# A change to a kernel

A Trainium2 kernel in raw Bass for eight cores. Each change is traced through the code before it is run; then its result is given, and at the end why.

## The inputs

The reference program's inputs, by name, type and shape, before any split over the cores:

~~~text
L0_attn_x: float32 [2, 1024, 128]
L0_attn_qkv_w: float32 [128, 384]
L0_attn_qkv_b: float32 [384]
L0_attn_w1w: float32 [128, 64]
L0_attn_w2w: float32 [128, 64]
L0_attn_r1w: float32 [128, 64]
L0_attn_r2w: float32 [128, 64]
L0_attn_memv_w: float32 [128, 128]
L0_attn_memv_b: float32 [128]
L0_attn_memg_w: float32 [128, 16]
L0_attn_memg_b: float32 [16]
L0_attn_mem_scale: float32 [16]
L0_attn_out_w: float32 [128, 128]
L0_attn_out_b: float32 [128]
L0_ffn_Wg: float32 [128, 8]
L0_ffn_W1: float32 [8, 128, 512]
L0_ffn_b1: float32 [8, 512]
L0_ffn_W2: float32 [8, 512, 128]
L0_ffn_b2: float32 [8, 128]
L1_attn_q_w: float32 [128, 128]
L1_attn_q_b: float32 [128]
L1_attn_k_w: float32 [128, 128]
L1_attn_k_b: float32 [128]
L1_attn_v_w: float32 [128, 128]
L1_attn_v_b: float32 [128]
L1_attn_o_w: float32 [128, 128]
L1_attn_o_b: float32 [128]
L1_ffn_ln1_g: float32 [128]
L1_ffn_ln1_b: float32 [128]
L1_ffn_Wqkv: float32 [128, 384]
L1_ffn_bqkv: float32 [384]
L1_ffn_Wo: float32 [128, 128]
L1_ffn_bo: float32 [128]
L1_ffn_ln2_g: float32 [128]
L1_ffn_ln2_b: float32 [128]
L1_ffn_gate_w: float32 [128, 8]
L1_ffn_W1: float32 [8, 128, 512]
L1_ffn_b1: float32 [8, 512]
L1_ffn_W2: float32 [8, 512, 128]
L1_ffn_b2: float32 [8, 128]
L1_ffn_rW1: float32 [128, 512]
L1_ffn_rb1: float32 [512]
L1_ffn_rW2: float32 [512, 128]
L1_ffn_rb2: float32 [128]
L1_ffn_coef_w: float32 [128, 2]
L1_ffn_coef_b: float32 [2]
~~~

## The kernel

This version passes the check below. Parts that the changes do not touch are left out, as marked.

~~~python
from contextlib import ExitStack
import numpy as np
import concourse.bass as bass
from concourse import mybir
ALU = mybir.AluOpType
ACT = mybir.ActivationFunctionType
AX_X = mybir.AxisListType.X
F32 = mybir.dt.float32
BF16 = mybir.dt.bfloat16
F32R = mybir.dt.float32r
P = 128
BATCH, SEQ, DIM = 2, 1024, 128
TB = SEQ // P
NT = BATCH * TB
HEADS, DH = 16, DIM // 16
# ... lines 16 to 27 left out
PARTS = 3
# ... lines 29 to 35 left out
SCALE = float(DH) ** -0.5
EPS = 1e-5
LINE = 6
PHI = LINE * (LINE + 1) // 2
CHUNKS = 3
CH = HEADS * PHI // CHUNKS
DECAY = 0.99
PAIRS = [(0, 1), (0, 2), (0, 3), (1, 2), (1, 3), (2, 3)]
WARM = 96
GATHER = QUAD
GATHERED = 2 * (DH + 1)
LOGITS1 = EXPERTS + 2
CONST_COLS = {"ident": P, "quarter": SHARES, "rank": EXPERTS, "pair_sum": CHUNKS * HEADS, "gather": GATHER,
              "gather_window": 2 * GATHER}
MASK_COLS = {"ident": P, "before": P, "ones": P, "own_first": P, "foreign_first": P, "later_key": P, "later_query": P,
             "window_keys": SPAN, "window_queries": WQ}
VEC = {"f0_b1": 0, "f1_b1": 32, "rb1": 64, "a0_b": 68, "f1_b": 71, "ln1_g": 74, "ln1_b": 75, "ln2_g": 76,
       "ln2_b": 77, "a1_qb": 78, "a1_kb": 79}
TOK = {"v": (0, DIM), "lines": (DIM, 3 * 4 * HEADS), "mem": (DIM + 3 * 4 * HEADS, DIM + HEADS)}
TOK_W = 2 * DIM + 3 * 4 * HEADS + HEADS
MEM_W = DIM + HEADS
GROUPS = [(1, 3, 0), (2, 2, 3), (3, 1, 5)]
PLACE = [0, 3, 5, 1, 4, 2]
def quads(tiles):
    return [tiles[at:at + 4] for at in range(0, len(tiles), 4)]
def offsets(cols):
    out, at = {}, 0
    for name, n in cols.items():
        out[name] = (at, n)
        at += n
    return out, at
RING = 3
BUFFERS = 4
LAG = 2
PT_RING = 4
LINE_STEPS = 12
MEM_START, MEM_STEP = 3.7, 0.73
BANKED = ("max", "scores", "rows", "mem_write", "mem_read", "mem_sums")
class Mode:
    def __init__(self, kind):
        self.kind = kind
        self.batches = BATCH if kind == "causal" else 1
        self.jobs = self.batches * HEADS // 2
        self.key_tiles = range(self.batches * TB)
        self.normed = range(QUARTER.stop) if kind == "quarter" else self.key_tiles
        self.out_tiles = QUARTER if kind == "quarter" else self.key_tiles
        self.TQ = QT if kind == "quarter" else TB
        self.QW = self.TQ * P
        self.projections = []
        for b in range(self.batches):
            if kind == "quarter":
                self.projections.append((0, 1, 0, self.QW, True))
            else:
                self.projections += [(0, b, at, BLK, at + BLK == SEQ) for at in range(0, SEQ, BLK)]
            self.projections += [(1, b, at, BLK, at + BLK == SEQ) for at in range(0, SEQ, BLK)]
        per = BLK // P
        if kind == "quarter":
            self.chunks = [[(kt + m, 0, QT, m * self.QW) for m in range(BLK // self.QW)] for kt in range(0, TB, BLK // self.QW)]
            self.units = [(t, at, BLK) for t in range(QT) for at in range(0, SEQ, BLK)]
        elif kind == "full":
            self.chunks = [[(kt, q, per, 0)] for kt in range(TB) for q in range(0, TB, per)]
            self.units = [(t, at, BLK) for t in range(TB) for at in range(0, SEQ, BLK)]
        elif kind == "causal":
            tiles = [(kt, q) for a in range(TB // 2 + 1) for kt in ([a] if a in (0, TB // 2) else [a, TB - a]) for q in range(kt, TB)]
            self.chunks = []
            for at in range(0, len(tiles), per):
                pieces = []
                for m, (kt, q) in enumerate(tiles[at:at + per]):
                    if pieces and pieces[-1][0] == kt:
                        pieces[-1][2] += 1
                    else:
                        pieces.append([kt, q, 1, m * P])
                self.chunks.append(pieces)
            self.units = [(t, at * P, w * P) for t, at, w in (
                (3, 0, 4), (4, 4, 1), (4, 0, 4), (5, 0, 4), (0, 0, 1), (6, 0, 4),
                (7, 0, 4), (1, 0, 2), (6, 4, 3), (7, 4, 4), (5, 4, 2), (2, 0, 3))]
        else:
            self.chunks = [[], []]
            self.units = [(t, 0, SPAN) for t in range(0, TB, 2)]
        self.H, self.U = len(self.chunks), len(self.units)
        self.stored_from = 1 if kind in ("window", "quarter") else self.jobs
# ... lines 117 to 122 stand in the diff
            timed.append((at, rank, len(timed), event))
        last = self.jobs * self.H - 1
        for i in range(last + 1 + LAG + 1):
            j, c = divmod(i, self.H)
            at = i / self.H
            if i <= last:
                if c == 0:
                    put(at, 0, "job", j, 0)
                put(at, 0, "scores", j, c)
            v = i - LAG
            if v > 0 and v % self.H == 0:
                put(at, 0, "gather", v // self.H - 1, 0)
            if 0 <= v <= last:
                put(at, 0, "values", *divmod(v, self.H))
                if v % self.H == self.H - 1:
# ... lines 138 to 148 stand in the diff
            for at, what in ((2.4, "norms"), (2.5, "roots"), (2.7, "rnorms")):
                put(at, 2, what, 0, 0)
            for t in range(NT):
                for m, what in enumerate(("mem_write", "mem_read", "mem_sums")):
                    put(MEM_START + MEM_STEP * (t + m / 3), 0, what, t, 0)
        return self.with_norms([event for *_, event in sorted(timed)])
    def with_norms(self, events):
        out, due = [], []
        last = max(m for m, e in enumerate(events) if e[0] == "max")
        for m, e in enumerate(events):
            out.append(e)
            if e[0] == "max":
                out += due
                due = []
            elif e[0] == "gather":
                (due if m < last else out).append(("norm",) + e[1:])
        return out + due
class Count:
    v = s = a = g = o = p = u = xn = xt = coef = coefT = picks = vp = aot = jobs = xs = projections = first = splits = 0
    parts = stored = s_in = step = var = std = gate = gexp = bias1 = slot = 0
    def __init__(self):
        self.w, self.w2, self.loads, self.rows = [0, 0], [0, 0], [0] * BUFFERS, [0, 0]
def build(nc, d, out):
    co, nconst = offsets(CONST_COLS)
    mo, nmask = offsets(MASK_COLS)
    CAUSAL, FULL, WINDOW, SHARE = (Mode(kind) for kind in ("causal", "full", "window", "quarter"))
    with ExitStack() as ctx:
        q_dram = nc.dram_tensor("q_stack_dram", (HEADS, ROWS, SEQ), BF16, kind="Internal").ap()
        k_dram = nc.dram_tensor("k_stack_dram", (HEADS, ROWS, PADDED), BF16, kind="Internal").ap()
        def sb(name, shape, dt=F32):
            return ctx.enter_context(nc.sbuf_tensor(name, shape, dt))
        def ps(name, shape):
            return ctx.enter_context(nc.psum_tensor(name, shape, F32))
        def sem(name):
            return ctx.enter_context(nc.semaphore(name))
        X = sb("X", [P, NT, DIM])
        LX = sb("LX", [P, NT, DIM])
        XN = sb("XN", [P, NT, DIM])
        XT = sb("XT", [P, BATCH, PADDED])
        stats = sb("stats", [P, NT, 6])
        mv = sb("mv", [P, NT, 2])
        spread = sb("spread", [P, NT, 2])
        rstd = sb("rstd", [P, NT, 2])
        const = sb("const", [P, nconst])
        nhalf = nmask - mo["later_key"][0]
        nmask = mo["later_key"][0]
        masks = sb("masks", [P, nmask], BF16)
        mask_in = LX[:, :, :].rearrange("p t c -> p (t c)")[:, 0:nmask]
        assert nmask <= 1536
        halves = sb("halves", [P, 2, P + nhalf], BF16)
        vec_rows = sb("vec_rows", [P, P])
        vec = sb("vec", [P, P])
        b2_0 = sb("b2_0", [WARM, DIM])
        b2_1 = sb("b2_1", [WARM, DIM])
        def C(name):
            return const[:, co[name][0]:co[name][0] + co[name][1]]
        def M(name):
            return masks[:, mo[name][0]:mo[name][0] + mo[name][1]]
        ident, identb = C("ident"), M("ident")
        quad_cols = ident.rearrange("p (q r) -> p q r", q=4)[:, :, 0:DH + 1]
        def selected(hh, s):
            return halves[STACK * hh:STACK * (hh + 1), s, 0:P]
        def half_mask(hh, s, name):
            at = P + mo[name][0] - mo["later_key"][0]
            return halves[STACK * hh:STACK * (hh + 1), s, at:at + mo[name][1]]
        a0_qk = sb("a0_qk", [P, 2 * DIM])
        a0_out = sb("a0_out", [P, DIM])
        a0_tok = sb("a0_tok", [P, TOK_W])
        w1_line = sb("w1_line", [P, 4 * HEADS])
        out_bias = sb("out_bias", [P, 3, DIM])
        mem_bias = sb("mem_bias", [P, MEM_W])
        a1_vb = sb("a1_vb", [P, DIM])
        vb_wide = sb("vb_wide", [P, 2, P])
        in_window = sb("in_window", [P, 2])
        gate_w = sb("gate_w", [P, EXPERTS + WARM])
        f0_gate, f1_gate = gate_w[:, 0:EXPERTS], gate_w[:, EXPERTS:2 * EXPERTS]
        coef_w = gate_w[:, 2 * EXPERTS:2 * EXPERTS + 2]
        f1_qkv = sb("f1_qkv", [P, 3 * DIM])
        f1_out = sb("f1_out", [P, DIM])
        LX_all = LX[:, :, :].rearrange("p t c -> p (t c)")
# ... lines 229 to 459 left out
        def _(sp):
# ... lines 461 to 487 left out
            def stacks(mode):
                def copy(j, which):
                    k = j % BUFFERS
                    parts, groups, _, dst, _, src, w = held(mode, which, j)
                    for hh in range(2):
                        at = (2 * j + hh) % HEADS * DH
                        for (part, count), (row, copies) in zip(groups, GROUP_ROWS):
                            into = dst[k][STACK * hh + row:STACK * hh + row + copies * DH, 0:w]
                            rows = parts[at:at + DH, part:part + count, src, 0:w]
                            if count < copies:
                                rows = rows.broadcast_to([DH, copies, w])
                            sp.dma_start(into, rows).then_inc(stack_in[k], 16)
# ... lines 500 to 524 left out
                for what, j, x in mode.schedule():
                    if what == "rows":
                        n.rows[j % 2] += 2
                        sp.wait_ge(rows_ready, n.a + j + 1)
                        rows = PARTS * mode.TQ
                        for hh in range(2):
                            at = STACK * hh + ROWS
                            sp.dma_start(QS[j % BUFFERS][at:at + PARTS, 0:mode.QW].rearrange("m (t q) -> m t q", q=P),
                                         max_rows[j % 2][rows * hh:rows * (hh + 1), :]).then_inc(rows_in[j % 2], 16)
# ... lines 534 to 544 left out
                for k in range(2):
                    sp.wait_ge(rows_in[k], 16 * n.rows[k])
# ... lines 547 to 563 left out
        def _(pool):
# ... lines 565 to 656 left out
            def attention(mode):
# ... lines 658 to 662 left out
                for what, j, _ in mode.schedule():
                    if what == "lines":
                        memory_step(j)
                    elif what == "split":
# ... lines 667 to 689 left out
        def _(pe):
# ... lines 691 to 734 left out
                        pe.matmul(bank[:, 0:len(tiles) * EXPERTS], M("before"),
                                  tiles_of(pick, tiles).rearrange("p t e -> p (t e)"),
                                  start=True, stop=False, skip_group_check=True)
# ... lines 738 to 790 left out
            def experts(layer, tiles):
# ... lines 792 to 795 left out
                for m, (e, b) in enumerate(units):
# ... lines 797 to 806 left out
                    side = SIDE(layer, tiles).get(m)
# ... lines 808 to 890 left out
            def stacked(k, rows, pair):
                return [(QS[k][STACK * hh:STACK * hh + rows], KS[k][STACK * hh:STACK * hh + rows], pair[:, hh]) for hh in range(2)]
# ... lines 893 to 971 left out
            def attention(mode):
# ... lines 973 to 976 left out
                for what, j, x in mode.schedule():
                    k = j % BUFFERS
                    if what == "scores":
                        at = n.g + H * j + x
                        if x == 0:
                            n.rows[j % 2] += 2
                            pe.wait_ge(rows_in[j % 2], 16 * n.rows[j % 2])
# ... lines 984 to 1002 left out
                    elif what == "rows":
                        pe.wait_ge(negparts_ready, n.splits + j + 1)
                        m, pair = slot_bank()
                        rows = 2 * PARTS * mode.TQ
                        pe.transpose(pair[0:rows, 0].bitcast(BF16)[:, 0:P], negparts[:, 0:rows], identb).then_inc(rows_out, 1)
# ... lines 1008 to 1073 left out
        def _(act):
# ... lines 1075 to 1084 left out
            def norm_turn(tiles, gb=None, twice=False, with_experts=False):
# ... lines 1086 to 1091 left out
                ahead = len(all_quads) if with_experts else 1
                for quad in all_quads[:ahead]:
                    root(quad)
                for q, quad in enumerate(all_quads):
                    if ahead <= q + 1 < len(all_quads):
# ... lines 1097 to 1175 left out
            def attention(mode):
                H = mode.H
                for what, j, x in mode.schedule():
# ... lines 1179 to 1190 left out
                    elif what == "rows":
                        rows = 2 * PARTS * mode.TQ
                        act.wait_ge(rows_out, n.splits + j + 1)
                        act.activation(max_rows[j % 2][0:rows, :], pair[0:rows, 0].bitcast(BF16)[:, 0:P], ACT.Copy).then_inc(rows_ready, 1)
# ... lines 1195 to 1248 left out
        def _(dve):
# ... lines 1250 to 1295 left out
            def gate(layer, seen, tiles):
# ... lines 1297 to 1299 left out
                ahead = min(2, len(quads(tiles)))
                split_tokens(tiles, 0, 1)
                prepare(layer, 0)
                split_tokens(tiles, 1, ahead)
# ... lines 1304 to 1332 left out
                else:
# ... lines 1334 to 1348 left out
                    for which, (pick, w) in enumerate(((pick1, w1), (pick2, w2))):
                        bank = v_take()
                        kept = tiles_of(g[2 + which], tiles)
                        dve.scalar_tensor_tensor(kept.rearrange("p t e -> p (t e)"), bank[:, 0:len(tiles) * EXPERTS],
                                                 float(CAPACITY), tiles_of(pick, tiles).rearrange("p t e -> p (t e)"),
# ... lines 1354 to 1357 left out
                split_tokens(tiles, ahead, len(quads(tiles)))
# ... lines 1359 to 1413 left out
            def experts(layer, tiles, twice=None):
# ... lines 1415 to 1419 left out
                for e in range(last + 1):
                    for b, block in enumerate(blocks):
# ... lines 1422 to 1428 left out
                        now = side.get(e * len(blocks) + b + 1)
# ... lines 1430 to 1484 left out
            def attention(mode):
# ... lines 1486 to 1489 left out
                for what, j, x in mode.schedule():
# ... lines 1491 to 1511 left out
                    elif what == "split":
# ... lines 1513 to 1619 left out
def constants(core):
# ... lines 1621 to 1626 left out
    def put(where, cols, name, value):
        where[:, cols[name][0]:cols[name][0] + cols[name][1]] = value
    far_off = -1e30
    put(const, co, "ident", row_ == col)
    put(const, co, "quarter", np.arange(SHARES)[None, :] == core % SHARES)
    put(const, co, "rank", EXPERTS - np.arange(EXPERTS)[None, :])
# ... lines 1633 to 1639 left out
    put(const, co, "gather", mine)
    put(const, co, "gather_window", np.concatenate([mine & (row_ // (2 * QUAD) == c) for c in range(2)], 1))
    put(mask, mo, "ident", row_ == col)
    put(mask, mo, "before", row_ < col)
    put(mask, mo, "ones", 1.0)
    put(mask, mo, "own_first", float(core // SHARES == 0))
    put(mask, mo, "foreign_first", float(core // SHARES == 1))
    put(mask, mo, "later_key", np.where(col > row_, far_off, 0.0))
    put(mask, mo, "later_query", np.where(row_ > col, far_off, 0.0))
    key = np.arange(SPAN)[None, :]
    put(mask, mo, "window_keys", np.where((key >= row_) & (key <= row_ + 2 * WIN), 0.0, far_off))
    query = np.arange(WQ)[None, :]
    put(mask, mo, "window_queries", np.where((row_ >= query) & (row_ <= query + 2 * WIN), 0.0, far_off))
# ... lines 1653 to 1673 left out
~~~

## The check

Each version is built for the chip and then run in the instruction-level simulator with its race detector on. The run must end, and the outputs must be finite and agree with the reference within bounds. A version can fail by a data race, a semaphore race, a deadlock, NaN or inf, wrong values, a read of memory that it has not written, or a refusal by the build. The simulator fills memory that was never written with NaN and refuses most reads of bytes that still belong to an earlier tile.

## Change 1, to the kernel above

~~~diff
--- before.py
+++ after.py
@@ -117,6 +117,10 @@
         self.lead, self.rows_lead = {"causal": (0.6, 0.35), "full": (0.3, 0.15)}.get(kind, (1.4, 0.85))
     def pieces(self, j):
         return 2 * 2 * (len(GROUP_ROWS) if j < self.stored_from else 1)
+    def begin(self, j):
+        return {1: -0.5, 2: 0.2, 3: 0.9}.get(j, j - 1 - self.lead) if self.lead > 1 else j - 1 - self.lead
+    def ahead(self, j):
+        return {0: 0.45, 1: 0.35, 2: 0.65}.get(j, self.rows_lead) if self.lead > 1 else self.rows_lead
     def schedule(self):
         timed = []
         def put(at, rank, *event):
@@ -138,11 +142,11 @@
                     put(at, 0, "take", v // self.H, 0)
         spent = np.cumsum([0] + [64 + w for _, _, w in self.units])
         for j in range(self.jobs):
-            start = j - 1 - self.lead
+            start, stop = self.begin(j), self.begin(j + 1)
             for u in range(self.U):
-                put(start + float(spent[u] + spent[u + 1]) / 2 / float(spent[-1]), 1, "max", j, u)
-            put(start + 1, 1, "split", j, 0)
-            put(j - self.rows_lead, 0, "rows", j, 0)
+                put(start + (stop - start) * float(spent[u] + spent[u + 1]) / 2 / float(spent[-1]), 1, "max", j, u)
+            put(stop, 1, "split", j, 0)
+            put(j - self.ahead(j), 0, "rows", j, 0)
         if self.kind == "causal":
             for step in range(LINE_STEPS):
                 put(step - 1 - self.lead, 2, "lines", step, 0)
~~~

### Trace

1. The diff, in order.
   - Hunk 1 adds `begin(j)` and `ahead(j)` to `Mode`. They differ from the old formulas only when `self.lead > 1`, so only for window and quarter (1.4, 0.85).
   - Hunk 2 moves the times of `max`, `split` and `rows`. It indirectly touches slot-bank order, QS/KS ring use, `negparts`, `max_rows`, `rows_in`, and norm placement in `with_norms`. No shape, buffer or instruction is added.

2. Causal and full. `begin(j)` gives `j - 1 - self.lead` and `ahead(j)` gives `self.rows_lead`. `stop - start` is 1 up to rounding, and a split stays at j - lead. Their order does not change in substance. The methods clash with no attribute printed.

3. New times for window and quarter.
   - begin is -2.4, -0.5, 0.2, 0.9, 1.6, 2.6 for j = 0..5.
   - Splits 0..3 fall at -0.5, 0.2, 0.9, 1.6. Before, they fell at -1.4, -0.4, 0.6, 1.6.
   - Rows 0..3 fall at -0.45, 0.65, 1.35, 2.15. Before: -0.85, 0.15, 1.15, 2.15.
   - From j = 4 all is as before. The last job, 7, still runs its maxima from 4.6 to 5.6.

4. Does each rows event still follow its split and precede its scores? `pe.wait_ge(negparts_ready, n.splits + j + 1)` needs split j earlier: -0.5 < -0.45, 0.2 < 0.65, 0.9 < 1.35. Scores j, c = 0 at time j waits on `rows_in[j % 2]`, and -0.45 < 0, 0.65 < 1, 1.35 < 2. The chain PE transpose, ACT copy, SP DMA, PE wait stays acyclic.

5. Can split j+1 overwrite `negparts` while transpose j reads it? Window spans are equal, and quarter's four units are all BLK wide assuming SEQ / BLK = 2, so the midpoints are 1/8, 3/8, 5/8, 7/8.
   - Maxima of job 1: -0.4125, -0.2375, -0.0625, 0.1125. All follow rows 0, and split 1 is at 0.2.
   - Job 2: 0.2875, 0.4625, 0.6375, 0.8125. The last follows rows 1 at 0.65, before split 2 at 0.9.
   - Job 3: 0.9875, 1.1625, 1.3375, 1.5125. The last follows rows 2 at 1.35, before split 3.

   Even without an explicit wait in the omitted DVE lines, a max matmul after the transpose sits between, and the Trainium skill states that matmuls start and complete in program order. The DVE consumes that max first. Alternation rows j, split j+1 holds.

6. Is `max_rows[j % 2]` overwritten under the SP read? Rows 2 is at 1.35, after PE passed scores 0 with `pe.wait_ge(rows_in[j % 2], 16 * n.rows[j % 2])`. ACT writes only after `rows_out` from that later transpose, so the two DMAs of job 0 have landed. Rows 3 at 2.15 follows scores 1 at 1. This same chain keeps the increments of job j+2 behind the wait for job j: no semaphore race on `rows_in`.

7. QS/KS ring of four. The load triggers are in omitted SP lines. Every moved max is later than before; the starts that change go, for job 1, from -1.4 to -0.5, for job 2 from -0.4 to 0.2, for job 3 from 0.6 to 0.9. A load tied to a `job` event therefore still precedes its use. Could a later max meet the reload of its buffer? Job 0 maxima end at about -0.74, job 3 ends at 1.5125. Buffer 0 is needed for job 4 before about 1.725, and buffer 3 for job 7, far later. A load tied to rows would keep order too: rows 1 at 0.65 before max 3, rows 2 at 1.35 before max 4.

8. Slot banks. PE, ACT and DVE walk the same `mode.schedule()`. New adjacency: split 0, rows 0, then max(1,0), with no max between split and transpose. PE simply waits for the split, which needs only job 0 maxima issued before. The ring accounting of `slot_bank` is left out, but no consumer is asked for an event later in the order.

9. `with_norms`. With QT = 2 and BLK = 512, quarter has H = 4, and gather 0 is at 1.5. Before, the next max was (4,0) at 1.725; now it is (3,3) at 1.5125, so norm 0 moves ahead of split 3. Its gather and `take` (1.25) still precede it, and the following take is at 2.25. Nothing printed ties a norm to a split. Window gather 0 at 2.0 meets the same max as before.

10. Weighing. No harmful inversion was found: rows still falls after its split, before its scores and before the next split for every changed j. The riskiest access is the `negparts` rewrite at split 3 after rows 2, closed by max(3,3) at 1.5125 on in-order PE. Residual risk lies in omitted load and slot code and in the moved norm 0. The forecast is a pass.

Verdict before the run: it passes the check (chance of passing: 86 in 100).

### Result

The version passed the check. It also gave the right result on a Trainium2 chip.

## Why change 1 passed

A near version deadlocked:

~~~text
DeadlockException: Deadlock detected!
simulate(): machine quiescent with 38 timeline(s) still parked — deadlock:
  core 0 I-1231: parked on SemWait { wait: SyncWait { sync_type: semaphore, id: 150, ant_name: Some("negmax_ready"), wait_mode: sem_ge_imm, wait_value: Some(25), wait_reg: None }, receive_overhead_ns: 35 }
  core 0 I-13131: parked on SemWait { wait: SyncWait { sync_type: semaphore, id: 155, ant_name: Some("rows_out"), wait_mode: sem_ge_imm, wait_value: Some(25), wait_reg: None }, receive_overhead_ns: 8 }
[cut]
~~~

From that version to this one:

~~~diff
--- before.py
+++ after.py
@@ -121,5 +121,5 @@
         return {1: -0.5, 2: 0.2, 3: 0.9}.get(j, j - 1 - self.lead) if self.lead > 1 else j - 1 - self.lead
     def ahead(self, j):
-        return {1: 0.35, 2: 0.65}.get(j, self.rows_lead) if self.lead > 1 else self.rows_lead
+        return {0: 0.45, 1: 0.35, 2: 0.65}.get(j, self.rows_lead) if self.lead > 1 else self.rows_lead
     def schedule(self):
         timed = []
~~~

The fragile place is job 0 in the window and quarter modes. `begin(1)` is -0.5 and split 0 is put at `stop`, so it sits at -0.5. The `rows` event for job 0 must come after the last of job 0's maxima in the same sorted schedule, because PE runs `pe.wait_ge(negparts_ready, n.splits + j + 1)` there before its transpose, and the split needs that max. `{0: 0.45, 1: 0.35, 2: 0.65}` puts it at -0.45, after the split and before scores 0 at 0.

The near version lacks the entry for 0, so `ahead(0)` is 0.85 and rows 0 falls at -0.85. Job 0's maxima span -2.4 to -0.5; with four equal units the last is at about -0.74. PE therefore waits for the split before issuing that last max, while the split needs that max. The message fits: one parked wait on `negmax_ready` at 25 and one on `rows_out` at 25. The second fits `act.wait_ge(rows_out, n.splits + j + 1)`, left without its transpose: 25 is job 0 of a mode if 24 jobs came before it, as 16 causal jobs and 8 of another mode would give. The code that waits on `negmax_ready` is not printed, so that wait is only likely a consumer of the missing max or split; the message prints no engine and the rest is cut. The rule, that an engine's queue cannot pass its own wait, comes from the code's order and the message.

The trace in hindsight. The forecast was right. Step 4 decided it: -0.5 < -0.45, 0.2 < 0.65, 0.9 < 1.35, each recounted.
Step 3 holds at "From j = 4 all is as before": `begin(4)` is 3 - 1.4 = 1.6 and rows 4 is at 3.15, both as in the old formulas.

Steps 7 and 8 rested on omitted load and slot-bank lines, and step 9 on unprinted norm waits; the pass settles those doubts for the simulator, and the chip run gave the right result. Step 5 assumed the omitted DVE order but gave the separating max for each job.

To carry over. When event times in a schedule shared by several engines move, recompute for every job, the first included, that each engine which waits at an event has by then issued every earlier step of its own that the feeder of that wait needs.
